# A change to a kernel

A Trainium2 kernel in raw Bass. Each change is traced through the code before it is run; then its result is given, and at the end why.

## The inputs

The reference program's inputs, by name, type and shape:

~~~text
x: float32 [2048, 64]
adj: int32 [2048, 2048]
L0_gnn_W: float32 [64, 64]
L0_gnn_a: float32 [128, 1]
L1_gnn_W: float32 [64, 64]
L1_gnn_a: float32 [128, 1]
L2_gnn_W: float32 [2, 64, 64]
L2_gnn_lin_w: float32 [2, 128, 32]
L2_gnn_lin_b: float32 [2, 32]
L2_gnn_attn: float32 [2, 32, 1]
L2_gnn_mlp_w: float32 [192, 64]
L2_gnn_mlp_b: float32 [64]
L3_gnn_w_k: float32 [64, 8]
L3_gnn_w_q: float32 [64, 8]
~~~

## The kernel

This version passes the check below. Parts that the changes do not touch are left out, as marked.

~~~python
import math
from contextlib import ExitStack
import concourse.bass as bass
from concourse import mybir
P = 128
N = 2048
F = 64
NB = N // P
CH = 1024
NCH = N // CH
CB = CH // P
HB = CB // 2
BANK = 512
U = 4
GAT = 4
SLOTS = 9
# ... lines 17 to 42 left out
def program(nc, xT_d, cst_d, late_d, adjT_d, out_d):
# ... lines 44 to 47 left out
    with ctx:
# ... lines 49 to 54 left out
        nadj = sb("nadj", [P, NB, N], bf16)
# ... lines 56 to 60 left out
        att = [big[:].bitcast(f32).rearrange("p (b n) -> p b n", b=NB), nadj[:].bitcast(f32)]
        wB = sb("wB", [P, N])
        aB = sb("aB", [P, N])
        KQ = wB[:].bitcast(bf16).rearrange("p (c t n) -> p c t n", c=NCH, t=2)
        row3 = sb("row3", [PARTS, CH], bf16)
# ... lines 66 to 100 left out
        pS = big[:, 5 * N:5 * N + CH].bitcast(f32)
        om = big[:, 5 * N + CH:6 * N].bitcast(f32)
        acc = [big[:, 5 * N:6 * N].bitcast(f32), tbuf]
        tb = big[:, 6 * N:6 * N + CH].bitcast(f32)
        eo = big[:, 6 * N + CH:7 * N].bitcast(f32)
        rp = big[:, 7 * N:7 * N + CH].bitcast(f32)
# ... lines 107 to 149 left out
        X = [ps(f"X{k}", [P, CH]) for k in range(2)]
        PROD = [ps(f"PROD{k}", [P, BANK]) for k in range(2)]
# ... lines 152 to 154 left out
        EB = PROD
# ... lines 156 to 160 left out
        ld_adj = [sem(f"ld_adj{k}") for k in range(SLOTS)]
# ... lines 162 to 228 left out
        kst_ready = sem("kst_ready")
        kT_psum = sem("kT_psum")
        kT_ready = sem("kT_ready")
        top_scores = sem("top_scores")
        top_read = sem("top_read")
        part_scores = sem("part_scores")
        part_read = sem("part_read")
        m3_ready = sem("m3_ready")
        mrow_psum = sem("mrow_psum")
        mrow_ready = sem("mrow_ready")
        s_ready = sem("s_ready")
        a_masked = sem("a_masked")
        a_ready = sem("a_ready")
        restored_psum = sem("restored_psum")
        x_restored = sem("x_restored")
        rowsum_ready = sem("rowsum_ready")
        rowsum_psum = sem("rowsum_psum")
        rowrec_ready = sem("rowrec_ready")
        rowrec_psum = sem("rowrec_psum")
        recB_ready = sem("recB_ready")
        q_psum = sem("q_psum")
        z_ready = sem("z_ready")
        zT_psum = sem("zT_psum")
        y_ready = sem("y_ready")
        out_ready = sem("out_ready")
        PART = [M, S, PROD[1]]
        EARLY = 2
# ... lines 256 to 269 stand in the diff
            if c_all == 0:
                return ()
            return ((0, 1, 4, 5, 10), (0, 1, 2, 3, 4))[c_all % NCH]
        def first_sum(c_all):
            return next(k for k in range(1, NB, 2) if k not in added(c_all))
        def added_by(c_all, k):
            return ADDS * (c_all - 1) + max(added(c_all).index(k), 1)
        def kept(c, k):
            return att[c][:, (k + CB) % NB if c == 0 else k, :]
        def blocks(c, hh):
            return slice(CB * c + HB * hh, CB * c + HB * (hh + 1))
        def bank(c, hh):
            return (EA, EB)[hh][c]
        def shift_bank(l, q):
            if l == 0 and q >= 2:
                return (PROD[1], M)[q - 2][:]
            return X[q // 2][:, (q % 2) * BANK:(q % 2 + 1) * BANK]
        def row_bank(n, hh):
            if n < NCH:
                return bank(n % 2, hh)
            return (X[1][:, 0:BANK] if n % 2 == 0 else M, EB[n % 2])[hh]
        def slot(n):
            return stage[:, SLOT_OF[n], :] if SLOT_OF[n] < 8 else aB[:, CH:N].bitcast(i32)
# ... lines 293 to 299 stand in the diff
            return sum(1 for m in range(n + 1) if not by_dve(m))
        def centred(n):
            return EA[n % 2] if n >= 6 else EB[n % 2]
        def again(c):
            return (M, PROD[0])[c]
        def sums_of(n):
            return EB[n % 2] if n >= 6 else EA[n % 2]
        def feat(hh):
            return slice(F * hh, F * (hh + 1))
        def cols(c):
            return slice(c * CH, (c + 1) * CH)
        def half_cols(c, hh):
            return slice(c * CH + hh * BANK, c * CH + (hh + 1) * BANK)
        @block.sync
        def _(sp):
            sp.dma_start(cst[:, 0:FIRST], cst_d[:, 0:FIRST]).then_inc(ld_c, 16)
            sp.dma_start(x[:], xT_d.rearrange("c p n -> p c n")).then_inc(ld_x, 16)
            for n in range(NCH * NB):
                if n == 1:
                    sp.dma_start(cst[:, FIRST:WIDTH], cst_d[:, FIRST:WIDTH]).then_inc(ld_w, 16)
                held = [m for m in range(n) if SLOT_OF[m] == SLOT_OF[n]]
                if held:
                    sp.wait_ge(adj_ready, held[-1] + 1)
                    if by_dve(held[-1]):
                        sp.wait_ge(adj8_dve, copies_by_dve(held[-1]))
                b = n % NB
                sp.dma_start(slot(n), adjT_d[b * P:(b + 1) * P, cols(n // NB)]).then_inc(ld_adj[SLOT_OF[n]], 16)
            sp.dma_start(late[:], late_d).then_inc(ld_late, 16)
# ... lines 328 to 332 left out
        def _(pool):
# ... lines 334 to 348 left out
            def below_one(c):
                pool.tensor_scalar(xq[:, c, :], x[:, c, :], -1.0, None, ALU.add).then_inc(xq_ready, 1)
            def mix_terms(c):
                pool.wait_ge(h0_ready, c + 1)
                pool.tensor_scalar(xq[:, c, :], h0[:, c, :], SLOPE, -(1 - SLOPE), ALU.mult, ALU.add).then_inc(xq_ready, 1)
# ... lines 354 to 378 left out
        def _(act):
# ... lines 380 to 395 left out
            def shift_rows(l, lo, hi):
                act.wait_ge(nv_param, 1 + l // 3)
                for q in range(lo, hi):
                    act.wait_ge(nv_psum, 4 * l + q + 1)
                    act.activation(aB[:, q * BANK:(q + 1) * BANK], shift_bank(l, q),
# ... lines 401 to 411 left out
            def sum_copy(l, c):
# ... lines 413 to 415 left out
                act.activation(pS, PROD[c][:], ACT.Copy).then_inc(p_copied, 1)
            def elu_exp(l, c):
# ... lines 418 to 421 left out
                elif 5 <= n <= 6:
                    act.wait_ge(h_ready, n - 4)
                elif n == 7:
# ... lines 425 to 451 left out
                ins.then_inc(y0_ready, 1)
            for n in range(NCH):
                square(n)
            def adjacency8(n):
                b, part = n % NB, cols(n // NB)
                act.wait_ge(adj_ready, n + 1)
                act.activation(adj[:, b, part], nadj[:, b, part], ACT.Identity, bias=1.0,
                               saturate=False).then_inc(adj8_act, 1)
            adjacency8(1)
            adjacency8(2)
            adjacency8(4)
            adjacency8(5)
            w_row(0)
            w_broadcast(0)
            for n in range(7, NB):
                if not by_dve(n):
                    adjacency8(n)
            for l in range(GAT):
                if l == 0:
                    adjacency8(NB)
                    adjacency8(NB + 1)
                shift_rows(l, 0, 4 if l else 2)
                w_row(2 * l + 1)
                if l == 0:
                    adjacency8(NB + 2)
                    w_broadcast(1)
                    adjacency8(NB + 3)
# ... lines 479 to 487 stand in the diff
                        w_broadcast(2 * l + 1)
                    if k == 14 and l == 2:
                        feature_squares()
                for k in range(NB):
                    exponential(l, 1, k)
                    if k == 1:
                        sum_copy(l, 0)
                    if k == 6:
                        elu_exp(l, 0)
                    if k == 11 and l < 2:
                        square(2 * l + 2)
                    if k == 11 and l == 3:
                        square(2 * GAT - 2)
                    if k == 13 and l == 3:
                        centred_copy(0)
                sum_copy(l, 1)
                elu_exp(l, 1)
                if l < 3:
                    w_row(2 * l + 2)
                if l < 2:
                    square(2 * l + 3)
                if l < 3:
                    w_broadcast(2 * l + 2)
            def max_rows(c):
                act.wait_ge(mrow_psum, c + 1)
                act.activation(KQ[KPAD:KROWS, c, 0, :], PROD[1][:].bitcast(bf16)[KPAD:KROWS, :], ACT.Copy).then_inc(mrow_ready, 1)
            def attention(s):
                act.wait_ge(s_ready, s + 1)
                act.activation(kept(s // NB, s % NB), X[s % 2][:], ACT.Exp).then_inc(a_ready, 1)
            def totals_copy(c):
                act.wait_ge(q_psum, c + 1)
                if c:
                    act.wait_ge(rowsum_psum, c)
                act.activation(sT, PROD[c][:], ACT.Copy).then_inc(rowsum_ready, 1)
            def reciprocal_copy(c):
                act.wait_ge(rowrec_psum, c + 1)
                act.activation(recB[c], (M, X[0])[c][:, 0:BANK], ACT.Copy).then_inc(recB_ready, 1)
            def turned(n):
                act.wait_ge(zT_psum, n + 1)
                q, c = n // NCH, n % NCH
                new = Y[q % 2][:, CB * c:CB * (c + 1), :].rearrange("p (h b) f -> p b h f", h=2)
                act.activation(new, back(n).rearrange("p (b h f) -> p b h f", b=HB, h=2),
                               ACT.Copy).then_inc(y_ready, 1)
            kq_rows(0)
            square(2 * GAT - 1)
            centred_copy(1)
            first_rows(0)
            kq_rows(1)
            first_rows(1)
            max_rows(0)
            for k in range(NB):
                attention(k)
                if k == LOW_AT + 2:
                    max_rows(1)
            for k in range(NB):
                attention(NB + k)
                if k == 2:
                    totals_copy(0)
                if k == 8:
# ... lines 547 to 554 left out
        def _(pe):
# ... lines 556 to 564 left out
            def repeat(bank_of, count):
                for _ in range(count):
                    pe.matmul(bank_of[:, 0:BANK], bigI[:], nadj[:, 0, 0:BANK], start=True, stop=True)
            def centre(n):
# ... lines 569 to 571 left out
                elif n % 2 == 0:
# ... lines 573 to 614 left out
                for hh in range(2):
                    last = pe.matmul(row_bank(n, hh)[:], ones3[:], row3[:, hh * BANK:(hh + 1) * BANK], start=True, stop=True)
                last.then_inc(wB_psum, 1)
            def root_broadcast(c):
                pe.wait_ge(wB_ready, 2 * (4 + c + 1))
                for b in range(CB):
                    hh, bb = b // HB, b % HB
                    col = rr[:, CB * c + b:CB * c + b + 1].broadcast_to([P, F])
                    last = pe.matmul(EB[c][feat(hh), bb * P:(bb + 1) * P], col, ident, start=True, stop=True)
                last.then_inc(rb_psum, 1)
            def reach_row():
                pe.wait_ge(vext_ready, 1)
                pe.wait_ge(p_copied, 5)
                pe.transpose(PROD[0][0:2, 0:P], vext[:], ident).then_inc(vrow_psum, 1)
            def reach_spread():
                pe.wait_ge(diag_ready, 1)
                pe.matmul(PROD[0][:, 0:2], onef2[:], diag2[:], start=True, stop=True).then_inc(range_psum, 1)
            def early_levels(l, lo, hi):
                pe.wait_ge(level_ready, 2 * l)
                pe.wait_ge(wh_ready, 2 * (2 * l + 1))
                for jb in range(lo, hi):
                    for q in range(4):
                        pe.matmul(M[WIN * q:WIN * (q + 1), :], level[:, jb, :],
                                  adj[:, jb, q * BANK:(q + 1) * BANK], start=jb == 0, stop=False)
            def top_levels(l):
                pe.wait_ge(level_ready, 2 * l + 1)
                pe.wait_ge(wB_ready, 2 * (2 * l + 1))
# ... lines 642 to 649 stand in the diff
                                         adj[:, jb, q * BANK:(q + 1) * BANK], start=jb == 0, stop=jb == NB - 1)
                if l:
                    last.then_inc(top_psum, 1)
                if l == 2:
                    root_broadcast(0)
                elif l:
                    repeat(X[0], 4)
                else:
                    for hh in range(2):
                        repeat(X[1][:, hh * BANK:(hh + 1) * BANK], 1)
                shift_products(l, 0, 4 if l else 2)
            def chunk_levels(c, jb):
                if by_dve(NB * c + jb):
                    pe.wait_ge(adj8_dve, copies_by_dve(NB * c + jb))
                else:
                    pe.wait_ge(adj8_act, copies_by_act(NB * c + jb))
                for q in range(2 * c, 2 * c + 2):
                    last = pe.matmul(M[WIN * q:WIN * (q + 1), :], level[:, jb, :],
                                     adj[:, jb, q * BANK:(q + 1) * BANK], start=jb == 0, stop=jb == NB - 1)
                if jb == NB - 1:
                    last.then_inc(top_psum, 1)
            def shift_products(l, lo, hi):
                pe.wait_ge(code_ready, l + 2 if l or lo else 1)
                if lo:
                    pe.wait_ge(wB_ready, 4)
                for q in range(lo, hi):
                    rows = slice(WIN * q, WIN * (q + 1))
                    pe.matmul(shift_bank(l, q), c16[rows, :], code[rows, :], start=True, stop=True).then_inc(nv_psum, 1)
            def mask(l, c, k):
                t = NB * (NCH * l + c) + k
                pe.wait_ge(x_written, t + 1)
                for hh in range(2):
                    for side in range(2):
                        last = pe.matmul(X[t % 2][feat(side), hh * BANK:(hh + 1) * BANK], bigI[:, feat(side)],
                                         nadj[:, k, half_cols(c, hh)], start=False, stop=True, skip_group_check=True)
                last.then_inc(x_masked, 1)
            def products(l, c, k):
                t = NB * (NCH * l + c) + k
                pe.wait_ge(p_ready, t + 1)
                for hh in range(2):
                    last = pe.matmul(PROD[c][feat(hh), :], Wh[l % 2][:, k, :], prob[:, t % U, hh * BANK:(hh + 1) * BANK],
# ... lines 691 to 758 left out
            pe.wait_ge(ld_x, 16)
            for n in range(NCH):
                centre(n)
            variances(0)
            pe.wait_ge(ld_w, 16)
            pe.wait_ge(prep_ready, 1)
            for l in range(GAT):
                last = pe.matmul(X[0][:, 16 + 2 * l:18 + 2 * l], wTt[:, l, :], av[:, l, :], start=True, stop=True)
            last.then_inc(pe_prep, 1)
            variances(1)
            pe.wait_ge(prep_ready, 3)
            pe.wait_ge(dve_const, 2)
            pe.wait_ge(wsq_ready, 1)
            pe.matmul(X[1][:, 0:FIX], onesf[0:F, 0:1].broadcast_to([F, P]), wsq[:], start=True,
                      stop=True).then_inc(norm_psum, 1)
            for n in range(NCH):
                features(n)
            pe.wait_ge(adj_ready, 1)
            repeat(X[1][:, BANK:CH], 6)
            w_rows(0)
            repeat(X[1][:, BANK:CH], 3)
            w_broadcast(0)
            repeat(X[1][:, BANK:CH], 10)
            for l in range(GAT):
                top_levels(l)
                w_rows(2 * l + 1)
                repeat(M, 17 if l else 8)
                if l == 0:
# ... lines 787 to 793 stand in the diff
                for c in range(NCH):
                    for p in range(NB // 2):
                        k = 2 * p
                        if p == 0 and l == 2:
                            pe.wait_ge(h0_ready, c + 1)
                        if c and p == NB // 2 - 1:
                            pe.wait_ge(p_ready, NB * (NCH * l + c + 1))
                            sums(l, c, k + 1)
                            products(l, c, k)
                            total(l, 1)
                            products(l, c, k + 1)
                            continue
# ... lines 806 to 824 stand in the diff
                            if p < NB // 2 - 1:
                                mask(l, c, k + 2 + i)
                            else:
                                mask(l, 1, i)
                        sums(l, c, k + 1)
                        if c == 0:
                            if p == 0 and l:
                                w_broadcast(2 * l + 1)
                            if p == 2 and l == 2:
                                root_broadcast(1)
                            continue
                        if p == 0:
                            total(l, 0)
                        if p == 1:
                            reciprocal_rows(l, 0)
                        if l < 2:
                            if p == 4:
                                centre(2 * l + 2)
                            if p == 5:
                                variances(2 * l + 2)
                        if l < 3:
                            if p == 2 and l == 2:
                                reach_row()
                            if p == 4 and l == 2:
                                reach_spread()
                            if p == 6:
                                if l == 2:
                                    pe.wait_ge(reachsq_ready, 1)
# ... lines 853 to 863 left out
                if l == 3:
                    repeat(X[0], 2)
# ... lines 866 to 868 left out
                if l < 2:
# ... lines 870 to 877 left out
                    repeat(X[0], 2)
                if l == 2:
# ... lines 880 to 883 left out
                    repeat(X[0], 4)
# ... lines 885 to 902 left out
            def max_rows(c):
                pe.wait_ge(m3_ready, c + 1)
                for b in range(CB):
                    last = pe.transpose(PROD[1][:].bitcast(bf16)[KPAD:KROWS, b * P:(b + 1) * P], w3[:, CB * c + b, :], identb[:])
                last.then_inc(mrow_psum, 1)
            def score_masks(s):
                c, jb = s // NB, s % NB
# ... lines 910 to 913 left out
                if by_product(s):
                    for hh in range(2):
                        for side in range(2):
                            pe.matmul(X[s % 2][feat(side), hh * BANK:(hh + 1) * BANK], bigI[:, feat(side)],
                                      nadj[:, jb, half_cols(c, hh)], start=True, stop=False, skip_group_check=True)
            def score(s):
                c, jb = s // NB, s % NB
                if s > 1:
                    score_masks(s)
                if jb == 0:
                    pe.wait_ge(mrow_ready, c + 1)
                for hh in range(2):
                    for side in range(2):
                        last = pe.matmul(X[s % 2][feat(side), hh * BANK:(hh + 1) * BANK],
                                         KQ[0:KROWS, jb // CB, 1, (jb % CB) * P + F * side:(jb % CB) * P + F * (side + 1)],
# ... lines 929 to 931 left out
            def propagate(out, c, src, jb):
                for hh in range(2):
                    last = pe.matmul(out[feat(hh), :], src[:, jb, :], kept(c, jb)[:, hh * BANK:(hh + 1) * BANK],
                                     start=jb == 0, stop=jb == NB - 1)
                return last
            def absorb(s):
                pe.wait_ge(a_ready, s + 1)
                if not by_product(s):
                    pe.wait_ge(a_masked, masked_before(s))
                last = propagate(PROD[s // NB], s // NB, Y[1], s % NB)
                if s % NB == NB - 1:
                    last.then_inc(q_psum, 1)
# ... lines 944 to 984 left out
            repeat(PROD[0], 2)
            top_score(5)
            repeat(PROD[0], 3)
            top_score(6)
            repeat(PROD[0], 4)
            top_score(7)
            repeat(PROD[0], 3)
            key_rows(1)
            pe.wait_ge(y0_ones, 1)
            pe.wait_ge(y0_ready, 1)
            first_turn(1)
            repeat(PROD[0], 3)
            pe.wait_ge(kT_ready, 3)
            for b in range(CB, NB):
                top_score(b)
                repeat(PROD[0], 2)
            pe.wait_ge(kT_ready, 4)
            pe.wait_ge(y0_ready, 2)
            part_score(0)
            part_score(1)
            score_masks(0)
            max_rows(0)
            score_masks(1)
            repeat(PROD[0], 2)
            score(0)
            score(1)
            for s in range(2 * NB):
                if s + 2 < 2 * NB:
                    score(s + 2)
                for h in range(EARLY + A_ROUND * s, min(EARLY + A_ROUND * (s + 1), 4 * CB)):
# ... lines 1015 to 1028 stand in the diff
                    n = NCH * q + c
                    for jb in range(NB):
                        if c == 0 and jb == 0:
                            pe.wait_ge(y_ready, n - 1)
                            if q > 1:
                                pe.wait_ge(z_ready, n - 2)
                        if c == 0 and jb == CB:
                            pe.wait_ge(y_ready, n)
                        if c == 1 and jb == 0:
                            pe.wait_ge(z_ready, n - 2)
                        last = propagate(PROD[c] if q % 2 == 0 else X[1][:, c * BANK:(c + 1) * BANK], c, Y[(q + 1) % 2], jb)
                        if q == 1 and c == 0:
                            if jb == 1:
                                row_totals(1)
                            if jb == 3:
                                spread_totals(1)
                        if jb == (6 if q == 1 else 3) and n - 1 < 3 * NCH and (c == 0):
                            turn(n - 1)
                        if jb == 4 and c == 1 and q < 3:
                            turn(n - 1)
                    last.then_inc(q_psum, 1)
        @block.vector
        def _(dve):
            steps = [0]
            def link(ins):
                steps[0] += 1
                ins.then_inc(dve_step, 1)
# ... lines 1056 to 1073 left out
            def variance(n):
                c = n % 2
                dve.wait_ge(var_psum, n + 1)
                dve.tensor_scalar(var[:, CB * c:CB * (c + 1)].rearrange("p (h b) -> p h b", h=2),
                                  sums_of(n)[:, 300:300 + CB].rearrange("p (b h) -> p h b", h=2), 1.0 / F, 1e-5,
                                  ALU.mult, ALU.add).then_inc(var_ready, 1)
# ... lines 1080 to 1106 left out
            def row_parts(n):
# ... lines 1108 to 1111 left out
                else:
                    link(dve.tensor_scalar(wS[:], u, cb[:, lf - 2:lf - 1], -(1 - SLOPE), ALU.add, ALU.mult))
# ... lines 1114 to 1120 left out
            def block_levels(l, lo, hi):
                v = uv[l % 2][:, lo:hi, 1]
                link(dve.scalar_tensor_tensor(gridz[:, lo:hi, :], v.unsqueeze(2).broadcast_to([P, hi - lo, WIN]),
                                              istep[:, l:l + 1], win.unsqueeze(1).broadcast_to([P, hi - lo, WIN]),
                                              ALU.mult, ALU.add))
                dve.tensor_scalar(level[:, lo:hi, :].bitcast(i16), gridz[:, lo:hi, :], 0.0, float(TOP), ALU.max,
                                  ALU.min).then_inc(level_ready, 1)
            def reach_maximum():
                dve.wait_ge(wsquare_ready, 1)
                link(dve.tensor_reduce(rowsq[:], g[:].rearrange("p c (b f) -> p (c b) f", f=F), AX.X, ALU.add))
                dve.tensor_reduce(vext[:, 0:1], rowsq[:], AX.X, ALU.max)
                dve.tensor_reduce(vext[:, 1:2], rowsq[:], AX.X, ALU.max).then_inc(vext_ready, 1)
            def reach_diagonal():
                dve.wait_ge(vrow_psum, 1)
                link(dve.tensor_reduce(rowx[:], PROD[0][0:2, 0:P], AX.X, ALU.max))
                dve.tensor_scalar(diag2[:], ident[0:2, 0:2], rowx[:], None, ALU.mult).then_inc(diag_ready, 1)
            def reach_square():
                dve.wait_ge(range_psum, 1)
                dve.tensor_scalar(rng[:, 0:1], PROD[0][:, 0:1], 1e-30, None, ALU.max).then_inc(reachsq_ready, 1)
            def reach_bound():
                dve.wait_ge(reach_ready, 1)
                link(dve.tensor_tensor(reach[:], reach[:], rng[:, 0:1], ALU.mult))
                link(dve.tensor_scalar(reach[:], reach[:], (1 - SLOPE) * 1.001 / REACH, SLOPE, ALU.mult, ALU.add))
# ... lines 1144 to 1147 left out
                signal(dve.scalar_tensor_tensor(nvb[:, 3:4], step[:, 3:4], float(LOW * WIN + LEAN), bound[:, 3:4],
                                                ALU.mult, ALU.add), nv_param, 2)
# ... lines 1150 to 1156 left out
            def value_bounds():
# ... lines 1158 to 1163 left out
                signal(dve.scalar_tensor_tensor(nvb[:, 0:FIX], step[:], float(LOW * WIN + LEAN), bound[:], ALU.mult,
                                                ALU.add), nv_param, 1)
# ... lines 1166 to 1171 left out
            def target_first(l, c, hh):
# ... lines 1173 to 1175 left out
                link(dve.scalar_tensor_tensor(low_rows(l, c, hh), aB[:, b], SLOPE, wB[:, b], ALU.mult, ALU.subtract))
            def target_second(l, c, hh):
                b = half_cols(c, hh)
                link(dve.tensor_tensor(aB[:, b], aB[:, b], low_rows(l, c, hh), ALU.min))
            def exponents(l, c, k):
# ... lines 1181 to 1183 left out
                elif k == 1:
                    dve.wait_ge(nv_ready, 4 * (l + 1) if l else 2)
                dve.scalar_tensor_tensor(X[t % 2][:], wB[:, cols(c)], v8[l % 2][:, k:k + 1], aB[:, cols(c)], ALU.max,
                                         ALU.add).then_inc(x_written, 1)
            def accumulate(l, c, k):
# ... lines 1189 to 1191 left out
                if k == 1:
                    ins = dve.tensor_tensor(acc[c], prob[:, (t - 1) % U, :], prob[:, t % U, :], ALU.add)
                else:
                    dve.wait_ge(p_added, added_by(c_all, k) - 1)
                    ins = dve.tensor_tensor(acc[c], acc[c], prob[:, t % U, :], ALU.add)
# ... lines 1197 to 1210 left out
            def shifted(l, c):
# ... lines 1212 to 1214 left out
                signal(dve.scalar_tensor_tensor(tb, rp, s, xq[:, c, :], ALU.mult, ALU.add), t_ready, n + 1)
            def activated(l, c):
                n = NCH * l + c
                dve.wait_ge(e_ready, n + 1)
                ins = dve.tensor_tensor((x, x, h1)[l][:, c, :], tb, eo, ALU.add)
# ... lines 1220 to 1226 left out
            def mlp_rows(c):
                dve.wait_ge(ld_late, 16)
                dve.wait_ge(mlp_psum, c + 1)
                ins = dve.scalar_tensor_tensor(x[:, c, :], EB[c][:], mb, x[:, c, :], ALU.add, ALU.add)
# ... lines 1231 to 1247 left out
                def spread(t):
                    return t[:, b].rearrange("p (h b) -> p h b", h=2).unsqueeze(3).broadcast_to([P, 2, HB, EMB])
                dve.tensor_tensor(new[:, :, :, 0, :], raw[:, :, :, 0:EMB], spread(ffk), ALU.mult)
                link(dve.tensor_tensor(new[:, :, :, 1, :], raw[:, :, :, EMB:], spread(ff), ALU.mult))
            def keys_split(c):
                dve.wait_ge(keys_clear, 3)
                link(dve.tensor_copy(parts[:, :, :, 0, :], kq[:]))
                link(dve.tensor_tensor(kqr[:], kq[:], parts[:, :, :, 0, :], ALU.subtract))
                link(dve.tensor_copy(parts[:, :, :, 1, :], kqr[:]))
                link(dve.tensor_tensor(kqr[:], kqr[:], parts[:, :, :, 1, :], ALU.subtract))
                link(dve.tensor_copy(parts[:, :, :, 2, :], kqr[:]))
                if c:
                    dve.wait_ge(kT_psum, c)
                Ks = Kst[:, :, 0:KR].rearrange("p n (a r) -> p n a r", a=PARTS)
                Qs = Qst[:, :, 0:KR].rearrange("p n (a b e) -> p n a b e", a=PARTS, b=PARTS)
                for t in range(PARTS):
                    dve.tensor_copy(Ks[:, :, t, :], parts[:, :, 0, :, :].rearrange("p n a e -> p n (a e)"))
                    ins = dve.tensor_copy(Qs[:, :, :, t, :], parts[:, :, 1, :, :])
                signal(ins, kst_ready, c + 1)
            dve.wait_ge(consts, N_C)
            dve.wait_ge(ld_c, 16)
            dve.tensor_copy(identb[:], ident).then_inc(dve_const, 1)
            dve.tensor_scalar(bigI[:], ident, BIG, None, ALU.mult).then_inc(dve_const, 1)
            dve.wait_ge(pe_prep, 1)
            dve.tensor_copy(cb[:], X[0][:, 8:10])
            dve.tensor_copy(av[:, 2:4, :], X[0][0:F, 0:4].rearrange("p (l t) -> p l t", l=2)).then_inc(prep_ready, 1)
            def mask_words(n):
                dve.wait_ge(ld_adj[SLOT_OF[n]], 16 * uses(n))
# ... lines 1276 to 1282 stand in the diff
                                      saturate=False).then_inc(adj8_dve, 1)
            convert(0)
            clip(0)
            variance(0)
            clip(1)
            convert(1)
            convert(2)
            dve.wait_ge(ld_w, 16)
            dve.wait_ge(pe_prep, 2)
            for hh in range(2):
                dve.tensor_copy(wt4[feat(hh), :, hh, F:F + 2],
                                X[0][feat(hh), 16:16 + 2 * GAT].rearrange("p (l t) -> p l t", l=GAT)).then_inc(prep_ready, 1)
            weight_squares()
            variance(1)
            convert(3)
            weight_norms()
            convert(4)
            features(0)
            for i in range(2):
                feature_rows(0, i)
            convert(5)
            row_parts(0)
            features(1)
            for i in range(2):
                feature_rows(1, i)
            convert(6)
            convert(7)
            row_parts(1)
            convert(8)
            value_bounds()
            for l in range(GAT):
                value_levels(l)
                if l == 0:
                    for n in range(9, NB):
                        convert(n)
                else:
                    for i in range(2):
                        feature_rows(2 * l + 1, i)
                    if l < 3:
                        shifted(l - 1, 1)
                if l == 0:
                    for n in range(NB - 1, NB + 2):
                        mask_words(n)
                top_codes(l + 2 if l else 1, slice(0, P if l else P // 2))
                if l == 0:
                    for n in range(NB + 2, NB + 4):
                        mask_words(n)
                if l == 2:
                    input_rows(0)
                if l == 1:
                    activated(l - 1, 1)
                if l:
                    row_parts(2 * l + 1)
                for hh in range(2):
                    target_first(l, 0, hh)
                    target_second(l, 0, hh)
                for k in range(NB):
                    exponents(l, 0, k)
# ... lines 1341 to 1347 stand in the diff
                            for hh in range(2):
                                target_first(0, 1, hh)
                                target_second(0, 1, hh)
                        continue
                    for i in ADD_BEHIND[0].get(k, ()):
                        accumulate(l, 0, i)
                    if k in (5, 9, 11, 13):
                        (target_second if k in (9, 13) else target_first)(l, 1, k // 10)
                    if k == 1 and l == 2:
                        activated(1, 1)
                    if k == 11 and l == 2:
                        input_rows(1)
                for k in range(NB):
                    exponents(l, 1, k)
                    for i in ADD_BEHIND[1].get(k, ()):
                        accumulate(l, 1, i)
                    if k == 4:
                        reciprocals(l, 0)
                    if k == 5:
                        falling(l, 0)
                    if k == 6:
                        rising(l, 0)
                    if l == 2:
                        if k == 1:
                            reach_maximum()
                        if k == 8:
                            reach_diagonal()
# ... lines 1375 to 1406 left out
                    keys_split(0)
                rising(l, 1)
                falling(l, 1)
                if l >= 2:
                    shifted(l, 1)
                if l == 2:
                    activated(l, 1)
                if l < 2:
                    clip(2 * l + 3)
                    variance(2 * l + 3)
                if l < 3:
                    features(2 * l + 3)
            def top_maxima(s):
                cs, b = s // CB, s % CB
                dve.wait_ge(top_scores, s + 1)
                dve.tensor_reduce(tops[:, b, cs:cs + 1], X[s % 2][:], AX.X, ALU.max).then_inc(top_read, 1)
            def part_maxima(h):
                b, q = h // 4, h % 4
                dve.wait_ge(part_scores, h + 1)
                dve.tensor_reduce(tops[:, b, 2 + q:3 + q], PART[h % 3][:], AX.X, ALU.max).then_inc(part_read, 1)
            def max_parts(c):
                if c:
                    dve.wait_ge(part_read, 4 * CB)
                    link(dve.tensor_reduce(wS[:], tops[:, :, 2:6], AX.X, ALU.max))
                else:
                    dve.wait_ge(top_read, NB)
                    link(dve.tensor_tensor(wS[:], tops[:, :, 0], tops[:, :, 1], ALU.max))
# ... lines 1434 to 1440 stand in the diff
                if c:
                    dve.wait_ge(rowrec_psum, c)
                dve.reciprocal(rec8[:], (M, X[0])[c][:, 0:CB]).then_inc(rowrec_ready, 1)
            def scaled(n):
                q, c = n // NCH, n % NCH
                dve.wait_ge(q_psum, n + 1)
                if n < NCH:
                    dve.wait_ge(recB_ready, n + 1)
                if n > 1:
                    dve.wait_ge(zT_psum, n - 1)
                    dve.wait_ge(restored_psum, min(n - 1, NCH))
                src = PROD[c][:] if q % 2 == 0 else X[1][:, c * BANK:(c + 1) * BANK]
                ins = dve.tensor_tensor(z[n % 2], src, recB[c], ALU.mult)
                signal(ins, z_ready, n + 1)
                if q % 2:
                    coef = (0.5, 1.0 / 6.0)[q // 2]
                    ins = dve.scalar_tensor_tensor(x[:, c, :], z[n % 2], coef, x[:, c, :], ALU.mult, ALU.add)
                    if q == 3:
                        ins.then_inc(out_ready, 1)
                    else:
                        link(ins)
            def restored(c):
                dve.wait_ge(restored_psum, c + 1)
                signal(dve.tensor_tensor(x[:, c, :], x[:, c, :], S[:], ALU.add), x_restored, c + 1)
            mlp_rows(1)
            top_maxima(0)
            clip(7)
            top_maxima(1)
            variance(7)
            for b in range(2, 4):
                top_maxima(b)
            norms(1)
            for b in range(4, 6):
                top_maxima(b)
            keys_scaled(1)
            keys_split(1)
            for b in range(6, CB):
                top_maxima(b)
            for b in range(CB, NB):
                top_maxima(b)
            max_parts(0)
# ... lines 1482 to 1492 stand in the diff
                scaled(n)
                if n == 1:
                    restored(1)
def kernel(**inputs):
    import numpy as np
    import concourse.bacc as bacc
    from concourse.bass_utils import run_bass_kernel_spmd
    a = {k: np.asarray(v) for k, v in inputs.items()}
    w = np.stack([a["L0_gnn_W"], a["L1_gnn_W"], a["L2_gnn_W"][0], a["L2_gnn_W"][1]])
    cst = np.zeros((P, WIDTH), dtype=np.float32)
    late = np.zeros((P, LATE_WIDTH), dtype=np.float32)
    def put(name, value, rows=slice(None)):
        to, table = (late, LATE) if name in LATE else (cst, CONST)
        at, width = table[name]
        to[rows, at:at + width] = value
    put("ident", np.eye(P))
    put("center", np.kron(np.eye(2), np.eye(F) - 1.0 / F))
    pick = np.zeros((P, 2))
    for strip in range(4):
        pick[32 * strip, strip % 2] = 1.0
    put("pick", pick)
    for hh in range(2):
        rows = slice(F * hh, F * (hh + 1))
        wide = np.zeros((F, GAT, 2, F + 2), dtype=np.float32)
        wide[:, :, hh, 0:F] = w.transpose(1, 0, 2)
        put("wt", wide.reshape(F, -1), rows)
        both = np.zeros((F, 3, 2, F), dtype=np.float32)
# ... lines 1520 to 1556 left out
~~~

## The check

Each version is built for the chip and then run in the instruction-level simulator with its race detector on. The run must end, and the outputs must be finite and agree with the reference within bounds. A version can fail by a data race, a semaphore race, a deadlock, NaN or inf, wrong values, a read of memory that it has not written, or a refusal by the build. The simulator fills memory that was never written with NaN and refuses most reads of bytes that still belong to an earlier tile.

## Change 1, to the kernel above

~~~diff
--- before.py
+++ after.py
@@ -256,14 +256,14 @@
         A_ROUND = 3
         LOW_AT = 10
         def by_product(s):
-            return s < 11 or s >= NB
+            return s < 11
         def masked_before(s):
             return sum(1 for m in range(s + 1) if not by_product(m))
         def back(n):
             return PROD[0][:] if n == 0 else (X[0][:, BANK:CH], M[:])[n % 2]
         ADD_BEHIND = ({3: (1,), 6: (4,), 8: (5,), 12: (10,)}, {3: (1,), 5: (2, 3), 7: (4,)})
         ADDS = 4
-        SLOT_OF = [n % SLOTS for n in range(NB)] + [(7, 8, 0, 1, 2, 3, 4, 5, 6, 7, 8, 4, 5, 6, 7, 8)[j] for j in range(NB)]
+        SLOT_OF = [n % SLOTS for n in range(NB)] + [(7, 8, 4, 5, 6)[j % 5] for j in range(NB)]
         block = ctx.enter_context(nc.Block())
         N_C = 6
         def added(c_all):
@@ -293,7 +293,7 @@
         def uses(n):
             return sum(1 for m in range(n + 1) if SLOT_OF[m] == SLOT_OF[n])
         def by_dve(n):
-            return n % 3 == 0 if n < NB else n in (NB + 11, NB + 13, NB + 15)
+            return n < NB and n % 3 == 0
         def copies_by_dve(n):
             return sum(1 for m in range(n + 1) if by_dve(m))
         def copies_by_act(n):
@@ -479,9 +479,8 @@
                 for k in range(NB):
                     exponential(l, 0, k)
                     if l == 0 and k % 2 and k < 12:
-                        for n in (NB + 3 + k, NB + 4 + k):
-                            if not by_dve(n):
-                                adjacency8(n)
+                        adjacency8(NB + 3 + k)
+                        adjacency8(NB + 4 + k)
                     if l == 0 and k == 13:
                         shift_rows(0, 2, 4)
                     if k == 3 and l:
@@ -642,8 +641,6 @@
                 for jb in range(CB if l else 0, NB):
                     if l == 0:
                         chunk_levels(0, jb)
-                        if jb in (9, 10, 12, 13):
-                            repeat(X[1][:, BANK:CH], 2)
                         continue
                     for q in range(4):
                         last = pe.matmul(M[WIN * q:WIN * (q + 1), :], level[:, jb, :],
@@ -787,7 +784,7 @@
                     chunk_levels(1, 0)
                     chunk_levels(1, 1)
                     w_broadcast(1)
-                    repeat(PROD[0], 6)
+                    repeat(PROD[0], 4)
                 pe.wait_ge(nv_ready, 4 * (l + 1) if l else 2)
                 mask(l, 0, 0)
                 mask(l, 0, 1)
@@ -806,19 +803,17 @@
                         if l == 0 and c == 0:
                             products(0, 0, k)
                             products(0, 0, k + 1)
-                            for i in range(2):
-                                if p < NB // 2 - 1:
-                                    mask(0, 0, k + 2 + i)
-                                else:
-                                    mask(0, 1, i)
-                            if p == 5:
-                                chunk_levels(1, NB - 2)
-                                chunk_levels(1, NB - 1)
+                            if p == 6:
+                                shift_products(0, 2, 4)
+                            if p < NB // 2 - 1:
+                                mask(0, 0, k + 2)
+                                mask(0, 0, k + 3)
                             sums(0, 0, k + 1)
-                            for jb in range(4 + k if p else 2, 6 + k if p < 5 else 0):
+                            for jb in range(4 + k if p else 2, 6 + k if p < 6 else 0):
                                 chunk_levels(1, jb)
-                            if p == 5:
-                                shift_products(0, 2, 4)
+                            if p == NB // 2 - 1:
+                                mask(0, 1, 0)
+                                mask(0, 1, 1)
                             continue
                         for i in range(2):
                             products(l, c, k + i)
@@ -1015,14 +1010,17 @@
                     part_score(h)
                 if s == LOW_AT + 1:
                     max_rows(1)
-                if s:
+                if 0 < s <= NB:
                     absorb(s - 1)
+                elif s > NB + 1:
+                    absorb(s - 2)
                 if s == NB + 4:
                     row_totals(0)
                 if s == NB + 6:
                     spread_totals(0)
                 if s == NB + 12:
                     turn(0)
+            absorb(2 * NB - 2)
             absorb(2 * NB - 1)
             for q in range(1, 4):
                 for c in range(NCH):
@@ -1276,7 +1274,7 @@
                 dve.tensor_scalar(nadj[:, n % NB, cols(n // NB)], slot(n), 0, -1.0, ALU.is_gt, ALU.add).then_inc(adj_ready, 1)
             def convert(n):
                 dve.wait_ge(ld_adj[SLOT_OF[n]], 16 * uses(n))
-                if n != NB - 1:
+                if n < NB - 1:
                     mask_words(n)
                 if by_dve(n):
                     dve.tensor_scalar(adj[:, n % NB, cols(n // NB)], slot(n), 0, None, ALU.is_gt,
@@ -1341,7 +1339,7 @@
                     if l == 0:
                         if k <= 10:
                             for n in range(NB + (5 if k > 1 else 4) + k, NB + 6 + (k if k else -1)):
-                                convert(n)
+                                mask_words(n)
                         if k == 13:
                             top_codes(2, slice(P // 2, P))
                         if k == NB - 1:
@@ -1434,7 +1432,8 @@
                 signal(split(wS[:], [w3[:, CB * c:CB * (c + 1), k] for k in range(PARTS)]), m3_ready, c + 1)
             def masked(s):
                 dve.wait_ge(a_ready, s + 1)
-                dve.scalar_tensor_tensor(kept(0, s), nadj[:, s, cols(0)], 1.0, kept(0, s), ALU.add,
+                c, jb = s // NB, s % NB
+                dve.scalar_tensor_tensor(kept(c, jb), nadj[:, jb, cols(c)], 1.0, kept(c, jb), ALU.add,
                                          ALU.mult).then_inc(a_masked, 1)
             def row_reciprocals(c):
                 dve.wait_ge(rowsum_psum, c + 1)
@@ -1482,11 +1481,13 @@
             for h in range(4 * CB):
                 part_maxima(h)
             max_parts(1)
-            for s in range(NB):
+            for s in range(2 * NB):
                 if not by_product(s):
                     masked(s)
-            row_reciprocals(0)
-            scaled(0)
+                if s == NB + 4:
+                    row_reciprocals(0)
+                if s == NB + 8:
+                    scaled(0)
             restored(0)
             row_reciprocals(1)
             for n in range(1, 4 * NCH):
~~~

### Trace

1. The hunks, in order.
- Constants: `by_product` loses `s >= NB`; the second half of `SLOT_OF` becomes `(7, 8, 4, 5, 6)[j % 5]`.
- `by_dve` is now true only for n < NB.
- ScalarE: `adjacency8(NB+3+k)` and `(NB+4+k)` run unconditionally (nadj, adj, `adj8_act`).
- PE `top_levels`: four dummy `repeat` calls on X[1] go.
- PE: `repeat(PROD[0], 6)` becomes 4.
- PE l=0, c=0 loop: masks, `chunk_levels(1, ..)` and `shift_products(0, 2, 4)` are regrouped (X, M, PROD[1]).
- PE attention loop: `absorb` trails by two for the second chunk.
- DVE: the `convert` condition changes; `mask_words` replaces `convert` for n ≥ 20.
- DVE `masked` now handles both chunks (att, nadj).
- DVE tail: masks for s up to 31, with `row_reciprocals(0)` after s=20 and `scaled(0)` after s=24.

2. Slots. n=16..20 take 7, 8, 4, 5, 6; n=21 takes 7 again; n=31 takes 7.
The SP load of n=21 waits `adj_ready` ≥ 17 (held n=16). n=20 holds n=15, which DVE copies, so SP also waits `adj8_dve` ≥ `copies_by_dve(15)` = 6 (0, 3, 6, 9, 12, 15).
n=31 waits `adj_ready` ≥ 27. One load per slot is in flight, so `16 * uses(n)` is exact.
Slot 8 is `aB[:, CH:N]`, last loaded for n=27. ScalarE's `shift_rows(0, 2, 4)` overwrites it at k=13, after `adjacency8(31)` waited `adj_ready` ≥ 32. That closes it. Some other aliases of `stage` are in left-out lines.

3. Do all mask words still appear in order? `convert(n)` for n < 15 calls `mask_words`; `convert(15)` only makes the adj copy; then 15, 16, 17; then 18, 19.
In the k loop: k=0 gives 20; k=1 gives 21, 22; k=2 gives 23; k=10 gives 31. That is 32 increments in index order.
ScalarE copies 16..19, then 20, 21 at k=1, and 30, 31 at k=11. `copies_by_act(31)` is 10 + 16 = 26, and exactly 26 increments are made.

4. Can the regrouped l=0 loop deadlock?
p=0: products 0, 1; masks 2, 3; then chunk 2..5. `chunk_levels(1, 5)` needs `adjacency8(21)`, on ScalarE after `exponential(0, 0, 1)`, which needs mask 1, issued before the loop. DVE produces word 21 after `exponents(0, 0, 1)`, with no dependence on PE's chunk.
Middle, p=3 (k=6): masks 8, 9, then chunk 10, 11, which need n=26, 27, copied at ScalarE k=7; mask 7 was issued at p=2.
p=5 (k=10): masks 12, 13, then chunk 14, 15, copied at k=11; mask 11 came at p=4. `top_psum` is raised here.
p=6 (k=12): products 12, 13, then `shift_products(0, 2, 4)` waits `code_ready` ≥ 2, from `top_codes(2, ..)` at DVE k=13. `exponents(0, 0, 13)` and mask 13 do not need anything PE issues later.
p=7: masks of chunk 1 wait `x_written` ≥ 17 and 18, from DVE after its targets at k=15, which use the shift rows supplied at p=6. No cycle appears.
For l=0 q=3, `shift_bank` is M, overwritten only after the codes were read from it: `code_ready` orders it.

5. Removed repeats. They are dummy matmuls with `start=True, stop=True` that carry no increment in `repeat`. X[1] is next written by later real work, and no wait goes with them. Closed.

6. Absorb indices. s=1..16 absorb 0..15; s=17 absorbs none; s=18..31 absorb 16..29; then 30 and 31 follow. Each occurs once, so the `q_psum` increments at 15 and 31 stay in order.
`masked_before(15)` = 5, `masked_before(16)` = 6, `masked_before(31)` = 21. DVE issues masked 11..31 in order, 21 increments. The counts agree.

7. Can the DVE tail wedge? `row_reciprocals(0)` follows masked(20) and waits `rowsum_psum` ≥ 1, from PE `row_totals(0)` at s=20, which follows only `absorb(18)`. `totals_copy(0)` on ScalarE waits `q_psum` ≥ 1, from `absorb(15)` at s=16.
`spread_totals(0)` at s=22 follows `absorb(20)`, whose mask precedes the reciprocal in DVE order. `scaled(0)` waits `recB_ready`; the exact ScalarE line behind `if k == 8` is left out. PE needs masked(25) only at s=27, later than the spread at s=22. Consistent on the printed lines.
`part_maxima` finishes 32 parts by PE s=10, so DVE reaches masked(11) before `absorb(11)` at s=12 needs it.

8. Who owns the mask bytes when `masked(s)` runs? For c=0, `kept` is `att[0][:, (k + CB) % NB, :]`, in `big`, and the mask is `nadj[:, jb, cols(0)]`: different tensors.
For c=1, `att` is `[big[:].bitcast(f32)..., nadj[:].bitcast(f32)]`, so `kept(1, jb)` is `nadj[:].bitcast(f32)[:, jb, :]`. nadj is `[P, NB, N]` in bf16: a block is 2048 × 2 = 4096 bytes, exactly 1024 fp32. So `kept(1, jb)` covers the whole of nadj block jb.
Question: is the chunk-1 mask consumed before Exp writes there? It occupies bytes 2048..4095 of the block, columns 1024..2047.

9. Trip s=16, jb=0. `score_masks(16)` no longer issues the bigI product, since `by_product(16)` is false. ScalarE runs `act.activation(kept(s // NB, s % NB), X[s % 2][:], ACT.Exp).then_inc(a_ready, 1)`, writing fp32 over all 4096 bytes of block 0.
DVE waits `a_ready` ≥ 17, then computes `(nadj[:, 0, cols(1)] + 1.0) * kept(1, 0)`. Those 1024 "mask" values are now the low and high halves of fp32 results 512..1023. The 0/-1 mask is gone.
s=23 (block 7) and s=31 (block 15) do the same. The semaphores order the accesses, so this is no race: the read is properly after the write, of bytes that were overwritten. The memory is initialised.
The old `s >= NB` branch protected it: PE read `nadj` into X before the score whose completion allowed Exp.

10. What do the values become? Even columns read the low 16 bits of an fp32 exponential as bf16. These are mantissa bits, roughly arbitrary; bits 14..7 all ones, about one in 256, means inf or NaN, and other patterns reach about 1e38.
There are 16 blocks × 128 partitions × 512 such reads, about one million, so thousands of non-finite factors are expected wherever the exponentials are nonzero with full mantissas. The Trainium skill page on ScalarE activation states FP32 internal compute and a cubic evaluated by fp32 FMAs, so full mantissas are natural. The definition of `f32` is left out; a dtype rounding those low bits would make the damage finite instead.
In-place order does not rescue it: output byte 4i stays below mask byte 2048 + 2i for every i < 1024, so each mask element is read as Exp left it.

11. `absorb(16..31)` feeds `kept(1, jb)` into PROD[1], `totals_copy(1)` takes sums from it, and every later propagation for c=1 uses the same blocks. A NaN factor contaminates whole columns and then the output.

12. Weighing. The slot, adjacency, loop and absorb changes hold on the printed lines. The chunk-1 mask read from nadj after Exp has overwritten it is certain on every schedule. Non-finite values are forecast first, with merely wrong finite values the alternative.

Verdict before the run: it produces NaN or inf (chance of passing: 3 in 100).

### Result

The version produced NaN or inf.

~~~text
NonfiniteError: nadj has 216 nan elements, 0.164794921875%
~~~

## Trying a fix

Steps 8 to 10 found it: 216 nan elements at 0.164794921875% means 131072 elements, 128 × 1024, the view of `nadj` that one chunk-1 `masked(s)` handles. `return s < 11` leaves chunk 1 to mask words that Exp has overwritten.

~~~diff
--- before.py
+++ after.py
@@ -257,5 +257,5 @@
         LOW_AT = 10
         def by_product(s):
-            return s < 11
+            return s < 11 or s >= NB
         def masked_before(s):
             return sum(1 for m in range(s + 1) if not by_product(m))
~~~

Scores 16 to 31 again take the mask by product before Exp writes their `nadj` block, and the vector engine issues only `masked(11)` to `masked(15)`, matching `masked_before(15)` = 5. The delayed absorbs then wait on `a_ready` alone; the reciprocal and `scaled(0)` stay in order. The remaining risk is a wrong value or a late race from the regrouped adjacency and shift work, which the NaN may have hidden. That risk looks small. Chance of passing: 92 in 100.

The patched version passed the check.

The pass confirms that chunk 1's mask, taken by product, is read before Exp reuses its bytes; the patched version was not run on a chip. It cures the fault but gives up vector-engine masking for chunk 1, which the change had added. The storage that `kept` picks is another place to mend. The regrouped loop and the delayed absorbs passed with the rest, and no run tested them alone.

## Why change 1 failed

The deciding rule comes from the code: a mask must be read before its bytes are reused. Before the change, `by_product(s)` was true for s ≥ 16, and PE folded chunk 1's mask into X ahead of the score that the Exp in `attention(s)` waits for.

A chip would be harmed too, because the semaphores themselves order this overwrite before the read (not run).

The trace in hindsight. The forecast was right. Step 9 decided it, on the aliasing worked out in step 8. One aside is false: step 5 says X[1] is next written by later real work, but the next write is the retained dummy `repeat(X[1][:, hh * BANK:(hh + 1) * BANK], 1)` near the end of `top_levels`; its conclusion still holds on the printed lines. Step 10 left open whether results carry full mantissas, since the definition of `f32` is left out; the reported NaNs settle that bits reaching the read form non-finite bf16 patterns. Step 7 rested partly on the left-out ScalarE line behind `if k == 8`, and step 2 on unseen aliases of `stage`. The failing run did not test the parts after the failing read or reach the contamination of step 11. The patched version ran to the end and passed, with the slots, the regrouped loop and the delayed absorbs in place, but with `masked(s)` issued for s = 11 to 15 only.

To carry over. When a mask moves from before a producer to after it, check whether the producer's output shares any of the mask's bytes, as the bitcast view does here, and compare both byte ranges block by block.
